# A change to a kernel

A Trainium2 kernel in Tile. Each change is traced through the code before it is run; then its result is given, and at the end why.

## The inputs

From the reference program:

~~~python
kernel_name = 'mk_gnn_preln_d1_gnn_r8_e49cb8'
_drawn_inputs = setup_inputs
def setup_inputs(seed: int=0):
    np.random.seed(seed)
    _w = jnp.asarray
    def _rec_inputs():
        import jax
        import jax.numpy as jnp
        _gk = jax.random.key(seed)
        x = -0.0003713 + 1 * jax.random.normal(jax.random.fold_in(_gk, 1), (6250, 256), jnp.float32)
        src = jax.random.randint(jax.random.fold_in(_gk, 2), (100000,), 0, 6250, jnp.int32)
        dst = jax.random.randint(jax.random.fold_in(_gk, 3), (100000,), 0, 6250, jnp.int32)
        _o = jnp.argsort(dst, stable=True)
        src = src[_o]
        dst = dst[_o]
        return (x, src, dst)
    x, src, dst = _rec_inputs()
    def _L0_gnn_setup():
        import jax, jax.numpy as jnp
        import numpy as np
        N = 6250
        E = 100000
        C = 256
        NOUT = 64
        NL = 4
        def _glorot(key, shape):
            fan_in, fan_out = (shape[-2], shape[-1])
            lim = np.sqrt(6.0 / (fan_in + fan_out)).astype(np.float32)
            return jax.random.uniform(key, shape, jnp.float32, -lim, lim)
        key = jax.random.key(seed)
        ks = jax.random.split(key, 16)
        inp = {'x': jax.random.normal(ks[0], (N, C), jnp.float32), 'src': jax.random.randint(ks[1], (E,), 0, N, jnp.int32), 'dst': jax.random.randint(ks[2], (E,), 0, N, jnp.int32), 'W1s': _glorot(ks[3], (NL - 1, C, C)), 'b1s': jax.random.normal(ks[4], (NL - 1, C), jnp.float32) * 0.01, 'W2s': _glorot(ks[5], (NL - 1, C, C)), 'b2s': jax.random.normal(ks[6], (NL - 1, C), jnp.float32) * 0.01, 'W3s': _glorot(ks[7], (NL - 1, C, C)), 'b3s': jax.random.normal(ks[8], (NL - 1, C), jnp.float32) * 0.01, 'cW1': _glorot(ks[9], (C, C)), 'cb1': jax.random.normal(ks[10], (C,), jnp.float32) * 0.01, 'cW2': _glorot(ks[11], (C, NOUT)), 'cb2': jax.random.normal(ks[12], (NOUT,), jnp.float32) * 0.01, 'cW3': _glorot(ks[13], (NOUT, C)), 'cb3': jax.random.normal(ks[14], (C,), jnp.float32) * 0.01}
        return inp
    _L0_gnn_all = _L0_gnn_setup()
    _L0_gnn_in = {k: v for k, v in _L0_gnn_all.items() if k in ('W1s', 'b1s', 'W2s', 'b2s', 'W3s', 'b3s', 'cW1', 'cb1', 'cW2', 'cb2', 'cW3', 'cb3')}
    del _L0_gnn_all
    return {'x': x, 'src': src, 'dst': dst, 'L0_gnn_W1s': _L0_gnn_in['W1s'], 'L0_gnn_b1s': _L0_gnn_in['b1s'], 'L0_gnn_W2s': _L0_gnn_in['W2s'], 'L0_gnn_b2s': _L0_gnn_in['b2s'], 'L0_gnn_W3s': _L0_gnn_in['W3s'], 'L0_gnn_b3s': _L0_gnn_in['b3s'], 'L0_gnn_cW1': _L0_gnn_in['cW1'], 'L0_gnn_cb1': _L0_gnn_in['cb1'], 'L0_gnn_cW2': _L0_gnn_in['cW2'], 'L0_gnn_cb2': _L0_gnn_in['cb2'], 'L0_gnn_cW3': _L0_gnn_in['cW3'], 'L0_gnn_cb3': _L0_gnn_in['cb3']}
def setup_inputs(seed=0):
    import zlib
    import numpy as np
    out = dict(_drawn_inputs(seed))
    spreads = {}
    factors = {'x': 36.531,
     'L0_gnn_b1s': 64.0,
     'L0_gnn_b2s': 39.015,
     'L0_gnn_b3s': 29.823,
     'L0_gnn_cb1': 200.0,
     'L0_gnn_cb2': 200.0,
     'L0_gnn_cb3': 200.0}
    for name, (base, spread) in spreads.items():
        noise = np.random.default_rng([zlib.crc32(name.encode()), seed]).standard_normal(out[name].shape)
        drawn = base * np.exp(spread * noise) if base else spread * noise
        out[name] = jnp.asarray(drawn.astype(out[name].dtype))
    for name, factor in factors.items():
        out[name] = (out[name] * factor).astype(out[name].dtype)
    return out
~~~

## The kernel

This version passes the check below. Parts that the changes do not touch are left out, as marked.

~~~python
from contextlib import ExitStack
import concourse.bass as bass
import concourse.tile as tile
from concourse import mybir
from concourse.masks import make_identity
from concourse._compat import with_exitstack
F32 = mybir.dt.float32
I32 = mybir.dt.int32
U8 = mybir.dt.uint8
F32R = mybir.dt.float32r
BF16 = mybir.dt.bfloat16
AF = mybir.ActivationFunctionType
OP = mybir.AluOpType
PSUM = bass.MemoryType.PSUM
DRAM = bass.MemoryType.DRAM
P = 128
# ... lines 17 to 36 left out
):
# ... lines 38 to 40 left out
    NLAYER = W1s.shape[0]
    NOUT = cW2.shape[1]
    EPS = 1e-5
    KC = C // P
    NT = -(-N // P)
# ... lines 46 to 52 left out
    GN = 4
    groups = [(t, min(GN, NT - t)) for t in range(0, NT, GN)]
    const = ctx.enter_context(tc.tile_pool(name="const", bufs=1))
# ... lines 56 to 67 left out
    lo = const.tile([P, NSLOT], F32, name="lo")
    off = const.tile([1, NSLOT], I32, name="off")
    slots = dram.tile([P * NSLOT, 1], I32, name="slots")
    tables = [dram.tile([N + 1, C], F32, name=f"table{l}") for l in range(NLAYER + 1)]
    for tb in tables:
        nc.scalar.dma_start(out=tb[N:N + 1, :], in_=zrow)
    def rows_io(ap, t0, n, sb, load):
        whole = n if t0 + n < NT or LAST == P else n - 1
        if whole:
            d = ap[t0 * P:(t0 + whole) * P, :].rearrange("(t p) c -> p t c", p=P)
            s = sb[:, :whole, :]
            nc.sync.dma_start(out=s if load else d, in_=d if load else s)
        if whole < n:
            d = ap[(t0 + whole) * P:N, :]
            s = sb[:LAST, whole, :]
            nc.sync.dma_start(out=s if load else d, in_=d if load else s)
    def load_x(pool, t0, n):
        xt = pool.tile([P, GN, C], F32, name="xt", bufs=3)
        if t0 + n == NT and LAST < P:
            nc.vector.memset(xt[:, n - 1, :], 0.0)
        rows_io(x, t0, n, xt, True)
        return xt
    acc3 = acc.rearrange("p (t c) -> p t c", c=C)
    def norm_relu(pool):
        for t0, n in groups:
            xt = load_x(pool, t0, n)
            for i in range(n):
                stats = pool.tile([P, nc.vector.BN_STATS_DIM], F32, name="stats")
                nc.vector.bn_stats(stats, xt[:, i, :])
# ... lines 97 to 99 left out
                nc.scalar.activation(std, mv[:, 1:2], AF.Sqrt, bias=eps)
# ... lines 101 to 103 left out
                nc.vector.tensor_scalar(h, xt[:, i, :], mv[:, 0:1], rstd[:, 0:1],
                                        op0=OP.subtract, op1=OP.mult)
                nc.scalar.activation(acc3[:, t0 + i, :], h, AF.Relu)
            rows_io(tables[0], t0, n, acc3[:, t0:t0 + n, :], False)
    with tc.tile_pool(name="prep", bufs=1) as prep, tc.tile_pool(
        name="norm", bufs=2
    ) as norm, tc.tile_pool(
        name="prep_ps", bufs=2, space=PSUM
    ) as pps, tc.tile_pool(name="prep_ps1", bufs=1, space=PSUM) as pps1:
# ... lines 113 to 146 left out
        before = prep.tile([P, P], F32, name="before")
        nc.vector.tensor_scalar(before, before_i, 0.0, None, op0=OP.is_gt)
# ... lines 149 to 153 left out
        for b in range(NB):
            nc.vector.tensor_scalar(eq[:, b, :], hi, float(b), None, op0=OP.is_equal,
                                    op1=OP.add, accum_out=cnt[:, b:b + 1])
# ... lines 157 to 159 left out
        nc.vector.tensor_scalar(tiles_i, tot, float(P - 1), None, op0=OP.add)
        nc.vector.tensor_scalar(tiles_i, tiles_i, 7, None, op0=OP.arith_shift_right)
        tiles = prep.tile([P, NB], F32, name="tiles")
        nc.vector.tensor_copy(tiles, tiles_i)
        ends = prep.tile([P, NB], F32, name="ends")
        nc.vector.tensor_tensor_scan(ends, ones_row[:, :NB], tiles, 0.0, op0=OP.mult, op1=OP.add)
        base = prep.tile([P, NB], F32, name="base")
        nc.vector.tensor_sub(base, ends, tiles)
        nc.vector.tensor_scalar(base, base, float(P), -1.0, op0=OP.mult, op1=OP.add)
        prior = pps1.tile([P, NB], F32, name="prior")
        nc.tensor.matmul(prior, before, cnt, start=True, stop=True)
# ... lines 171 to 174 left out
        nc.vector.tensor_scalar(tt_i[:NB], tot_t[:NB], float(P - 1), None, op0=OP.add)
# ... lines 176 to 180 left out
        first = prep.tile([P, 1], F32, name="first")
        nc.vector.tensor_copy(first[:NB], start_t[:NB])
        begun = prep.tile([P, NSLOT], F32, name="begun")
        nc.vector.tensor_scalar(begun[:NT], iota_t[:NT], first[:NT, 0:1], None, op0=OP.is_ge)
        for s in range(0, NSLOT, 512):
# ... lines 186 to 188 left out
            nc.vector.tensor_scalar(off[:, s:s + w], row[:, :w], -1.0, float(C),
                                    op0=OP.add, op1=OP.mult)
        rank = prep.tile([P, EC], F32, name="rank")
        nc.vector.memset(rank, 0.0)
        for b in range(NB):
            run = pps.tile([P, EC], F32, name="run")
            nc.vector.tensor_tensor_scan(run, ones_row, eq[:, b, :], base[:, b:b + 1],
                                         op0=OP.mult, op1=OP.add)
            nc.vector.copy_predicated(rank, eq[:, b, :], run)
        slot = prep.tile([P, EC], I32, name="slot")
# ... lines 199 to 201 left out
        nc.vector.tensor_scalar(slot, slot, 7, None, op0=OP.arith_shift_right)
        addr = prep.tile([P, EC], I32, name="addr")
        nc.vector.scalar_tensor_tensor(addr, lane, float(NSLOT), slot, op0=OP.mult, op1=OP.add)
        scatters = []
        for c in range(EC):
# ... lines 207 to 214 left out
            scatters.append(st.ins)
        norm_relu(norm)
        held = prep.tile([P, NSLOT], I32, name="held")
        ld = nc.sync.dma_start(out=held, in_=slots.rearrange("(p t) one -> p (t one)", p=P))
        for st in scatters:
            tc.add_manual_dep(
                ld.ins, st.name,
                mybir.DependencyInfo(mybir.DependencyClass.Sync, mybir.DependencyReason.DATA),
                reason="the scatters don't wait for each other",
            )
        nc.vector.tensor_scalar(idx, held, 7, None, op0=OP.arith_shift_right)
# ... lines 226 to 234 left out
    def load_b(name, ap):
# ... lines 236 to 238 left out
        with nc.allow_non_contiguous_dma(reason="a bias, by partition"):
# ... lines 240 to 246 left out
    layers = []
    for l in range(NLAYER):
        layers.append((
# ... lines 250 to 257 left out
    work = ctx.enter_context(tc.tile_pool(name="work", bufs=2))
    gath = ctx.enter_context(tc.tile_pool(name="gath", bufs=24))
    hots = ctx.enter_context(tc.tile_pool(name="hots", bufs=AHEAD + 4))
    ps_e = ctx.enter_context(tc.tile_pool(name="ps_e", bufs=3, space=PSUM))
    ps_m = ctx.enter_context(tc.tile_pool(name="ps_m", bufs=5, space=PSUM))
    def aggregate(table):
        rows, hot, at = {}, {}, {}
# ... lines 265 to 272 left out
        with tc.manual_schedule(engines={mybir.EngineType.DVE}):
            for j in range(AHEAD):
                ready(j)
            for j in range(NTILE):
                if j % GR == 0:
                    _, at = nc.values_load_multi_w_load_instructions(
# ... lines 279 to 284 left out
                nc.tensor.matmul(sums, hot.pop(j), rows.pop(j), start=True, stop=True)
                dest = acc[:, bass.ds(at[j % GR], C)]
                nc.vector.tensor_tensor(dest, dest, sums, OP.add)
    def dense(hin, k, w, b, m, width, name):
        mc = -(-m // P)
        mp = min(m, P)
        ht = work.tile([P, KC, GN * P], F32, name=name)
        for i in range(mc):
            ps = ps_m.tile([P, GN * P], F32, name="ps")
            for c in range(k):
                nc.tensor.matmul(ps[:mp, :width], w[:, c, i * P:i * P + mp], hin[:, c, :width],
                                 start=(c == 0), stop=(c == k - 1))
            nc.scalar.activation(ht[:mp, i, :width], ps[:mp, :width], AF.Relu, bias=b[:mp, i:i + 1])
        return ht
    def mlp(weights, mid, table):
        w1, b1, w2, b2, w3, b3 = weights
        for t0, n in groups:
            width = n * P
            ht = work.tile([P, KC, GN * P], F32, name="ht")
            for c in range(KC):
                ps = ps_m.tile([P, GN * P], F32, name="ps")
                for i in range(n):
                    nc.tensor.transpose(ps[:, i * P:(i + 1) * P],
                                        acc3[:, t0 + i, c * P:(c + 1) * P], ident)
                nc.vector.tensor_copy(ht[:, c, :width], ps[:, :width])
            h1 = dense(ht, KC, w1, b1, C, width, "h1")
            h2 = dense(h1, KC, w2, b2, mid, width, "h2")
            if table is None:
                xt = load_x(work, t0, n)
                nc.gpsimd.tensor_tensor(xt[:, :n, :], xt[:, :n, :],
                                        b3[:, None, :].to_broadcast([P, n, C]), OP.add)
                o = work.tile([P, GN, C], F32, name="o")
            for i in range(0, n, 2):
                m = min(2, n - i)
                ps = ps_m.tile([P, 2, C], F32, name="ps")
                for q in range(m):
                    cols = slice((i + q) * P, (i + q + 1) * P)
                    if table is None:
                        nc.tensor.matmul(ps[:, q, :], h2[:mid, 0, cols], w3, start=True, stop=True)
                    else:
                        for c in range(KC):
                            nc.tensor.matmul(ps[:, q, :], h2[:, c, cols], w3[:, c, :],
                                             start=(c == 0), stop=(c == KC - 1))
                if table is None:
                    nc.vector.tensor_tensor(o[:, i:i + m, :], ps[:, :m, :], xt[:, i:i + m, :], OP.add)
                else:
                    nc.vector.tensor_tensor(acc3[:, t0 + i:t0 + i + m, :], ps[:, :m, :],
                                            b3[:, None, :].to_broadcast([P, m, C]), OP.add)
            if table is None:
                rows_io(out, t0, n, o, False)
            else:
                rows_io(table, t0, n, acc3[:, t0:t0 + n, :], False)
    for l in range(NLAYER):
        aggregate(tables[l])
        mlp(layers[l], C, tables[l + 1])
    aggregate(tables[NLAYER])
    mlp(head, NOUT, None)
# ... lines 342 to 362 left out
):
# ... lines 364 to 366 left out
    NLAYER = W1s.shape[0]
    NOUT = cW2.shape[1]
    EPS = 1e-5
    KC = C // P
    NT = -(-N // P)
# ... lines 372 to 374 left out
    GSUB = 64 // GD
    HW = NT * GD
    W = 512
# ... lines 378 to 389 left out
    gone = [(0, 4), (4, 4), (8, 4), (12, 4), (16, 3), (44, 4), (48, 1)]
    panels = [(19, 3), (22, 4), (26, 4), (30, 4), (34, 3), (37, 3), (40, 4), (44, 4)]
    S0 = 2 * panels[0][0]
    assert gone[-2] == panels[-1] and sorted(
        b + i for b, n in gone[:-2] + gone[-1:] + panels for i in range(n)) == list(range(NT))
    NQ = len(gone)
    PW = 4 * T
    left = [T * sum(n for _, n in gone[:q]) for q in range(NQ + 1)]
    const = ctx.enter_context(tc.tile_pool(name="const", bufs=1))
    dram = ctx.enter_context(tc.tile_pool(name="dram", bufs=1, space=DRAM))
    ps_g = ctx.enter_context(tc.tile_pool(name="ps_g", bufs=1, space=PSUM))
    ps_m = ctx.enter_context(tc.tile_pool(name="ps_m", bufs=2, space=PSUM))
# ... lines 402 to 412 left out
    tables = [dram.tile([N, C], F32, name=f"table{l}") for l in range(NLAYER + 1)]
    w31d = [dram.tile([P, (KC + 1) * C], F32, name=f"w31_{l}") for l in range(NLAYER)]
    mats = [dram.tile([P, n, NT * P], U8, name=f"mat{p}") for p, (_, n) in enumerate(panels)]
    def rows_io(ap, t0, n, sb, load):
        whole = n if t0 + n < NT or LAST == P else n - 1
        if whole:
            d = ap[t0 * P:(t0 + whole) * P, :].rearrange("(t p) c -> p t c", p=P)
            s = sb[:, :whole, :]
            nc.sync.dma_start(out=s if load else d, in_=d if load else s)
        if whole < n:
            for r0, r1 in ((0, LAST // 16 * 16), (LAST // 16 * 16, LAST)):
                d = ap[(t0 + whole) * P + r0:(t0 + whole) * P + r1, :]
                s = sb[r0:r1, whole, :]
                nc.sync.dma_start(out=s if load else d, in_=d if load else s)
    def load_w(name, ap, pool, queue, **kw):
        k = ap.shape[0] // P
        w = pool.tile([P, k, ap.shape[1]], F32, name=name, **kw)
        queue.dma_start(out=w, in_=ap.rearrange("(k p) n -> p k n", p=P))
        return w
    def load_biases(pool):
        R = 3 * NLAYER + 2
# ... lines 434 to 441 left out
        bias = const.tile([P, KC, R], F32, name="bias")
        def turn():
            ps = ps_m.tile([P, W], F32, name="ps")
            for k in range(KC):
                nc.tensor.transpose(ps[:, k * R:(k + 1) * R], rows[:, k * P:(k + 1) * P],
                                    ident[:R, :R])
            nc.scalar.copy(bias, ps[:, :KC * R].rearrange("p (k r) -> p k r", k=KC))
        n = NLAYER + 1
        return turn, ([bias[:, :, l] for l in range(n)],
                      [bias[:, :, n + l] for l in range(NLAYER)] + [bias[:, :, R - 1]],
                      [bias[:, :, n + NLAYER + l] for l in range(NLAYER)])
    def fused(pool, w3_aps, w1_aps):
        loaded = []
        def load(l):
            if l < NLAYER:
                loaded.append((load_w("w3", w3_aps[l], pool, nc.scalar, bufs=2),
# ... lines 458 to 461 left out
        for l in range(NLAYER):
            w3, w1 = loaded[l]
            w3t = pool.tile([P, KC, C], F32, name="w3t", bufs=1)
            for k in range(KC):
                ps = ps_m.tile([P, W], F32, name="ps")
                for i in range(KC):
                    nc.tensor.transpose(ps[:, i * P:(i + 1) * P], w3[:, i, k * P:(k + 1) * P],
                                        ident)
                nc.scalar.copy(w3t[:, k, :], ps[:, :C])
# ... lines 471 to 474 left out
            for i in range(KC + 1):
                ps = ps_m.tile([P, W], F32, name="ps")
                for k in range(KC):
                    left = w3t[:, k, i * P:(i + 1) * P] if i < KC else b3b[:, k, :]
                    nc.tensor.matmul(ps[:, :C], left, w1[:, k, :], start=(k == 0),
                                     stop=(k == KC - 1))
                nc.scalar.copy(w[:, i, :], ps[:, :C])
# ... lines 482 to 493 left out
    def ask(n):
        for _ in range(min(n, len(asks))):
            to, e, at = asks.pop(0)
            got = nc.gpsimd.indirect_dma_start(
                out=to, out_offset=None, in_=e.rearrange("(o e) -> o e", o=1),
                in_offset=bass.IndirectOffsetOnAxis(ap=at, axis=1),
            )
            after(got, "edges are asked for a few at a time")
    def look(pool):
        firsts_i = pool.tile([1, EB], I32, name="near_i", bufs=1)
        with nc.allow_non_contiguous_dma(reason="each tile's first destination"):
            nc.sync.dma_start(out=firsts_i, in_=bass.AP(tensor=dst.tensor, offset=dst.offset,
                                                        ap=[[0, 1], [P, EB]]))
        FAR = 1 << 20
        run = pool.tile([P, EC + 1], I32, name="run", bufs=1)
        nc.gpsimd.memset(run, FAR)
# ... lines 510 to 522 left out
        nc.gpsimd.tensor_scalar(edge, edge, 0.5, None, op0=OP.add)
# ... lines 524 to 527 left out
        for h in range(2):
            e0, e1 = h * (EB // 2), EB // 2 if h == 0 else EB
            ps = ps_m.tile([P, W], F32, name="ps")
            nc.tensor.matmul(ps[:NSUB, :e1 - e0], ones[0:1, :NSUB], firsts[:, e0:e1],
                             start=True, stop=True)
            nc.vector.tensor_scalar(junk[:NSUB, e0:e1], ps[:NSUB, :e1 - e0], low[:NSUB, 0:1], None,
                                    op0=OP.is_lt, op1=OP.add, accum_out=half[:NSUB, h:h + 1])
        at = pool.tile([P, 1], F32, name="at_f", bufs=1)
        nc.vector.tensor_tensor(at[:NSUB], half[:NSUB, 0:1], half[:NSUB, 1:2], OP.add)
        nc.vector.tensor_scalar(at[:NSUB], at[:NSUB], -1.0, float(P), op0=OP.add, op1=OP.mult)
        nc.vector.tensor_scalar(at[:NSUB], at[:NSUB], 0.0, float(E - NEAR), op0=OP.max, op1=OP.min)
        at_i = pool.tile([P, 1], I32, name="at_i", bufs=1)
        nc.vector.tensor_copy(at_i[:NSUB], at[:NSUB])
# ... lines 541 to 547 left out
        for q, (b, _) in enumerate(gone):
# ... lines 549 to 561 left out
        for q in range(GSUB + 1):
            if q < DV:
                nc.vector.tensor_scalar(junk[:NSUB], near[:NSUB], float(GD * q), None,
                                        op0=OP.is_lt, op1=OP.add, accum_out=less[:NSUB, q:q + 1])
            else:
                nc.scalar.activation(junk2[:NSUB], near[:NSUB], AF.Sign, bias=edge[:NSUB, q:q + 1],
                                     accum_out=less[:NSUB, q:q + 1])
                yield
        nc.vector.tensor_scalar(less[:NSUB, DV:], less[:NSUB, DV:], -0.5, float(NEAR // 2),
                                op0=OP.mult, op1=OP.add)
        first = pool.tile([P, GSUB + 1], F32, name="first", bufs=1)
        nc.vector.tensor_scalar(first[:NSUB], less[:NSUB], at[:NSUB, 0:1], None, op0=OP.add)
        starts = pool.tile([NSUB, GSUB], I32, name="starts", bufs=1)
        nc.vector.tensor_scalar(starts, first[:NSUB, :GSUB], float(E - P), None, op0=OP.min)
        wd = pool.tile([P, GSUB, P], I32, name="wd", bufs=1)
        ws = pool.tile([P, GSUB, P], I32, name="ws", bufs=1)
        for q in range(GSUB):
            for w, e in ((wd, dst), (ws, src)):
                asks.append((w[:NSUB, q, :], e, starts[:, q:q + 1]))
# ... lines 581 to 583 left out
        some = pool.tile([P, NQ, PW], F32, name="rel", bufs=1)
        nc.vector.tensor_copy(both[:NSUB, 0:1], first[:NSUB, 0:1])
# ... lines 586 to 589 left out
        ps = ps_m.tile([P, W], F32, name="ps")
        for q in range(NQ):
            nc.tensor.matmul(ps[:PW, 2 * q:2 * q + 2], sel[:NSUB, q, :], both[:NSUB, :],
                             start=True, stop=True)
        spread = pool.tile([P, NQ, 2], F32, name="spread", bufs=1)
        nc.vector.tensor_copy(spread[:PW], ps[:PW, :2 * NQ].rearrange("p (q t) -> p q t", t=2))
        part = pool.tile([P, NQ], F32, name="part", bufs=1)
        nc.vector.scalar_tensor_tensor(part[:PW], spread[:PW, :, 1], float(-T), spread[:PW, :, 0],
                                       op0=OP.mult, op1=OP.add)
        for q, (b, _) in enumerate(gone):
            nc.vector.tensor_scalar(part[:PW, q:q + 1], part[:PW, q:q + 1], place[:PW, 0:1],
                                    float(T * P * b), op0=OP.add, op1=OP.add)
# ... lines 602 to 607 left out
        nc.vector.tensor_scalar(base[:PW], spread[:PW, :, 1], -1.0, None, op0=OP.add)
        gds = pool.tile([P, 2, NQ, P], I32, name="near_i", bufs=1)
        gd, gs = gds[:, 0], gds[:, 1]
        for q, (_, n) in enumerate(gone):
            for w, e in ((gd, dst), (gs, src)):
                asks.append((w[:n * T, q, :], e, from_i[:n * T, q:q + 1]))
        yield
        H = GSUB // 4
        for q0 in range(0, GSUB, H):
# ... lines 617 to 625 left out
            nc.vector.scalar_tensor_tensor(f[:NSUB], r[:NSUB], 1.0, hi[:NSUB],
                                           op0=OP.add, op1=OP.add)
# ... lines 628 to 634 left out
            for t, o in ((r, cT), (f, loT)):
                for i in range(0, H, 4):
                    ps = ps_m.tile([P, W], F32, name="ps")
                    for k in range(4):
                        nc.tensor.transpose(ps[:, k * NSUB:(k + 1) * NSUB], t[:NSUB, i + k, :],
                                            ident[:NSUB, :NSUB])
                    nc.scalar.copy(o[:, q0 + i:q0 + i + 4, :],
                                   ps[:, :4 * NSUB].rearrange("p (q s) -> p q s", q=4)[:, :, S0:])
# ... lines 643 to 646 left out
        for q, (_, n) in enumerate(gone):
# ... lines 648 to 652 left out
        for t, o in ((fd, rel), (fs, idx)):
            ps = ps_m.tile([P, W], F32, name="ps")
            for q, (_, n) in enumerate(gone):
                nc.tensor.transpose(ps[:, left[q]:left[q + 1]], t[:n * T, q, :],
                                    ident[:n * T, :n * T])
            if o is rel:
                nc.vector.tensor_scalar(o, ps[:, :left[NQ]], -1.0, None, op0=OP.add)
            else:
                nc.vector.tensor_copy(o, ps[:, :left[NQ]])
# ... lines 662 to 674 left out
        nc.vector.scalar_tensor_tensor(wrong[:NSUB, 2:3], first[:NSUB, GSUB:], float(E),
# ... lines 676 to 684 left out
        bad = ps_m.tile([P, W], F32, name="ps")
        nc.tensor.matmul(bad[:1, :4], ones[:, 0:1], wrong, start=True, stop=True)
        total = pool.tile([1, 1], F32, name="total", bufs=1)
        nc.vector.tensor_reduce(total, bad[:1, :4], axis=mybir.AxisListType.X, op=OP.add)
        nc.vector.tensor_scalar(good, total, 0.0, None, op0=OP.is_equal)
        yield
    def normed(pool, ps_t, ps_z):
# ... lines 692 to 698 left out
        def load(t0):
# ... lines 700 to 703 left out
            rows_io(x, t0, n, xs[t0], True)
        def moments(s):
# ... lines 706 to 710 left out
            if (i0 + n) % G == 0 or i0 + n == NT:
# ... lines 712 to 714 left out
                nc.scalar.activation(std[:, :m], mv[:, t0:t0 + m, 1], AF.Sqrt, bias=eps)
# ... lines 716 to 718 left out
        def scale(s):
            i0, n = pairs[s]
            h[s] = pool.tile([P, 2, C], F32, name="h", bufs=2)
            for i in range(i0, i0 + n):
                nc.scalar.activation(h[s][:, i - i0, :], xs[i // G * G][:, i % G, :], AF.Relu,
                                     bias=shift[:, i:i + 1], scale=rstd[:, i:i + 1])
        def turn(s):
            n = pairs[s][1]
            hs = h.pop(s)
            pt = ps_t.tile([P, W], F32, name="agg")
# ... lines 729 to 735 left out
        def times(s):
            n = pairs[s][1]
            t = ht.pop(s)
            zp[s] = ps_z.tile([P, W], F32, name="bp")
# ... lines 740 to 750 left out
        def low(s):
            i0, n = pairs[s]
            nc.vector.tensor_tensor(XY[:, i0:i0 + n, C:],
                                    zp.pop(s)[:, :n * C].rearrange("p (i c) -> p i c", c=C),
                                    XY[:, i0:i0 + n, :C].bitcast(F32), OP.subtract)
        def keep(s):
            i0, n = pairs[s]
            rows_io(tables[0], i0, n, zs.pop(s), False)
# ... lines 759 to 764 left out
        for s in range(len(pairs) + 5):
            if s % (G // 2) == 0 and s and s * 2 + 3 * G < NT:
                load(s * 2 + 3 * G)
            for lag, f in ((3, high), (0, scale), (1, turn), (2, times), (-G, moments), (3, low),
                           (5, keep)):
                if 0 <= s - lag < len(pairs) and (f is not moments or s - lag >= G):
                    f(s - lag)
            yield
    with tc.manual_schedule():
        with tc.tile_pool(name="prep", bufs=2) as prep, tc.tile_pool(
            name="ps_t", bufs=2, space=PSUM
        ) as ps_t, tc.tile_pool(name="ps_z", bufs=2, space=PSUM) as ps_z:
# ... lines 777 to 783 left out
            turn_biases, (b1, b2, b3) = load_biases(prep)
            ahead_w = fused(prep, [W3s[l] for l in range(NLAYER)],
                            [W1s[l + 1] for l in range(NLAYER - 1)] + [cW1])
# ... lines 787 to 794 left out
            for _ in range(2 * NLAYER):
# ... lines 796 to 804 left out
        work = ctx.enter_context(tc.tile_pool(name="work", bufs=1))
        mat = {}
        weights = {}
        def load_weights(l):
            w2 = load_w("w2", W2s[l] if l < NLAYER else cW2, work, nc.sync)
            if l < NLAYER:
                w3 = work.tile([P, KC + 1, C], F32, name="w3")
# ... lines 812 to 820 left out
        batches = [(p, s, q0) for p, (b0, n) in enumerate(panels)
                   for s in range(2 * b0, 2 * (b0 + n)) for q0 in range(0, GSUB, BATCH)]
# ... lines 823 to 838 left out
                lo = hots.tile([P, BATCH, P], BF16, name="lo", bufs=2)
                one_hot(lo, lanes, pairs[s][:, 1, q0:q0 + BATCH, :], P)
                hot[k] = [lo]
        def high_hot(hots, k):
            if k < len(batches):
# ... lines 844 to 846 left out
                hot[k].append(hi)
        def build(hots, ats, ps_b):
# ... lines 849 to 852 left out
            step = 0
            for k, (p, s, q0) in enumerate(batches):
                i, half = divmod(s - 2 * panels[p][0], 2)
                if half == 0 and q0 == 0:
                    at = ats.tile([P, NT, P], U8, name="at", bufs=2)
                lo, hi = hot.pop(k)
                if q0 == 0:
                    pair(hots, k + each)
                for q in range(0, BATCH, 2):
# ... lines 862 to 865 left out
                    bp = ps_b.tile([P, W], F32, name="bp")
# ... lines 867 to 871 left out
                    o = at[:, :, d:d + 2 * GD].rearrange("p h (i d) -> p h i d", i=2)
                    v = bp[:, :2 * HW].rearrange("p (i h d) -> p h i d", i=2, d=GD)
                    step += 1
                    if step % 4:
# ... lines 876 to 878 left out
                    if half and q0 + q + 2 == GSUB:
                        own = at[:, panels[p][0] + i, :]
                        nc.vector.tensor_tensor(own, own, ident, OP.add)
                        nc.sync.dma_start(out=mats[p][:, i, :], in_=at.rearrange("p h d -> p (h d)"))
                    yield
        CH = 7
        def fetch(l, p):
            n = panels[p][1]
            c = len(mat.setdefault((l, p), [])) * P
# ... lines 888 to 902 stand in the diff
            nc.scalar.copy(XY[:, j:j + m, :C], z[:, :m, :])
            later(1, lambda: nc.vector.tensor_tensor(XY[:, j:j + m, C:], z[:, :m, :],
                                                     XY[:, j:j + m, :C].bitcast(F32), OP.subtract))
        def reload(l, j):
            if (l, j) in used and (l, j) in kept and l < NLAYER:
                wanted.append((l, j))
                bring()
        def bring():
            while wanted and lent[0] < BACK:
                l, j = wanted.pop(0)
                lent[0] += 1
                z = work.tile([P, 1, C], F32, name="back", bufs=BACK)
                if j == NT - 1 and LAST < P:
                    nc.vector.memset(z, 0.0)
                rows_io(tables[l + 1], j, 1, z, True)
                def back(j=j, z=z):
                    split(j, 1, z)
                    later(1, given)
                later(5, back)
# ... lines 922 to 935 stand in the diff
                    h2.append(work.tile([P, KC, W], F32, name="h2"))
                ps = ps_m.tile([P, W], F32, name="ps")
# ... lines 938 to 945 stand in the diff
                if end:
                    xt = late.tile([P, 2, C], F32, name="xt", bufs=3)
                    if b0 + i + m == NT and LAST < P:
                        nc.vector.memset(xt[:, m - 1, :], 0.0)
                    rows_io(x, b0 + i, m, xt, True)
                    nc.vector.tensor_tensor(xt[:, :m, :], xt[:, :m, :],
                                            w3[1][:, None, :].to_broadcast([P, m, C]), OP.add)
                ps = ps_m.tile([P, W], F32, name="ps")
                for q in range(m):
                    nodes = slice((i + q) * P, (i + q + 1) * P)
                    o = ps[:, q * C:(q + 1) * C]
                    if end:
                        nc.tensor.matmul(o, h2[0][:mp, 0, nodes], w3[0], start=True, stop=True)
                    else:
                        for c in range(KC):
                            nc.tensor.matmul(o, h2[0][:, c, nodes], w3[:, c, :],
                                             start=(c == 0), stop=(c == KC - 1))
# ... lines 963 to 973 stand in the diff
                    blocks = range(b0 + i, b0 + i + m)
                    kept.update((l, j) for j in blocks)
                    if all((l, j) in used for j in blocks):
                        split(b0 + i, m, z)
                    else:
                        for j in blocks:
                            reload(l, j)
# ... lines 981 to 993 stand in the diff
                self.first = None
                self.end = ends[l] - TAIL
                self.blocks = [(b, n, i, left[q] + i * T)
                               for q, (b, n) in enumerate(gone) for i in range(n)
                               if l == 0 or (b, n) != panels[-1]]
                self.alone = {b + i for b, n, i, _ in self.blocks}
                self.visits = [(g, rounds) for g in range(len(self.blocks)) for rounds in VISITS[l > 0]]
                self.n = len(self.visits)
                self.rows = {}
                self.order = [(g, k, h) for g, rounds in self.visits for k in self.tiles(rounds)
                              for h in range(2)]
                self.upto = [0]
                for _, rounds in self.visits:
                    self.upto.append(self.upto[-1] + 2 * len(self.tiles(rounds)))
# ... lines 1008 to 1013 stand in the diff
            def send(self, upto):
                while self.sent < min(upto, len(self.order)):
                    g, k, h = self.order[self.sent]
                    t = gath.tile([P, C], F32, name="rows")
                    self.rows[g, h, k] = t
                    o = self.blocks[g][3] + h * TS + k
                    got = nc.gpsimd.indirect_dma_start(
                        out=t, out_offset=None, in_=tables[self.l][:, :],
                        in_offset=bass.IndirectOffsetOnAxis(ap=idx[:, o:o + 1], axis=0),
                    )
                    after(got, "rows are asked for evenly over a layer")
                    self.sent += 1
            def advance(self):
                if self.first is None:
# ... lines 1028 to 1035 stand in the diff
                g, rounds = self.visits[v]
                o = self.blocks[g][3]
                self.hots = {}
                for r in rounds:
                    hot = work.tile([P, 2, 2, Q], F32, name="hot", bufs=6)
                    for i, k in enumerate(ROUNDS[r]):
                        if k is not None:
                            self.hots[r, i] = hot[:, i, :, :]
                            nc.vector.tensor_tensor(
                                hot[:, i, :, :],
# ... lines 1046 to 1048 left out
            def add(self):
                v = self.done
                g, rounds = self.visits[v]
                b, n, i, _ = self.blocks[g]
# ... lines 1053 to 1057 left out
                for r in rounds:
                    for h in range(2):
                        for m, k in enumerate(ROUNDS[r]):
                            if k is not None:
# ... lines 1062 to 1065 left out
                self.done += 1
                if self.done < self.n:
                    self.one_hots(self.done)
                if end:
                    self.finish(b, n, i, self.sums)
            def finish(self, b, n, g, sums):
                u = work.tile([P, C], F32, name="u", bufs=1)
                nc.vector.tensor_tensor(u, XY[:, b + g, :C].bitcast(F32),
                                        XY[:, b + g, C:].bitcast(F32), OP.add)
                used.add((self.l, b + g, 0))
                if (self.l, b + g, 1) in used:
                    used.add((self.l, b + g))
                    reload(self.l, b + g)
                later(1, lambda: after(nc.vector.tensor_tensor(u, u, sums[:, :C], OP.add),
                                       "a full product stands behind the sums"))
                if g == 0:
                    self.h1 = work.tile([P, KC, W], F32, name="h1", bufs=2)
                h1 = self.h1
                def turn():
                    if g % 2 == 0:
                        self.pt = ps_g.tile([P, KC, 2 * P], F32, name="pt")
                    i = g % 2
                    for c in range(KC):
                        nc.tensor.transpose(self.pt[:, c, i * P:(i + 1) * P],
                                            u[:, c * P:(c + 1) * P], ident)
                    if i == 1 or g == n - 1:
                        for c in range(KC):
                            nc.scalar.activation(h1[:, c, (g - i) * P:(g + 1) * P],
# ... lines 1094 to 1101 stand in the diff
        units = [(0, -1, j) for j in range(PRE)] + [
# ... lines 1103 to 1109 stand in the diff
            beside = panels[p + 1][1] / 3 if l == 0 and p >= 0 else 0
            when.append(when[-1] + (panels[p][1] + 2 + beside if p >= 0 else 7))
        VISITS = [[[0, 1, 2], [3, 4, 5]], [[0, 1, 2], [3, 4, 5]]]
        layers = [Gathered(l) for l in range(NLAYER + 1)]
        ready, ring = [PRE], {}
        def prepare(u):
            while ready[0] < min(u, len(units)):
                l, p, j = units[ready[0]]
                if l and late is None:
                    return
                if j % CH == 0:
                    while len(mat.get((l, p), ())) < min(NT, j + 3 * CH):
                        fetch(l, p)
                    if j >= NT - 2 * CH and ready[0] + NT < len(units):
                        fetch(*units[ready[0] + NT][:2])
                n = panels[p][1]
                a = rings.tile([P, W], F32R, name="a")
                o = a[:, :n * P].rearrange("p (i d) -> p i d", i=n)
                if l == 0 or j % 2 == 0:
                    nc.scalar.copy(o, mat[l, p][j])
                else:
                    nc.vector.tensor_copy(o, mat[l, p][j])
                ring[ready[0]] = a
                ready[0] += 1
        def product(l, p, ps_a, beside):
            b0, n = panels[p]
            w = n * P
# ... lines 1137 to 1143 stand in the diff
                    goal = goals[u - PRE]
                    while built[0] < goal:
                        next(beside)
                        built[0] += 1
                a = ring.pop(u)
                for c in range(KC):
                    for half in range(2):
                        o = half * C + c * P
                        mm = nc.tensor.matmul(agg[c][:, :w], XY[:, j, o:o + P], a[:, :w],
# ... lines 1153 to 1155 left out
                if p == last[l]:
                    used.add((l, j, 1))
                    if (l, j, 0) in used or j not in layers[l].alone:
                        used.add((l, j))
                        reload(l, j)
            h1 = work.tile([P, KC, W], F32, name="h1", bufs=2)
            hurry = p == last[l]
            for c in range(KC):
                if hurry and c:
                    nc.vector.tensor_scalar(h1[:, c, :w], agg[c][:, :w], b1[l][:, c:c + 1], 0.0,
                                            op0=OP.add, op1=OP.max)
# ... lines 1167 to 1173 stand in the diff
        for l, p, j in units[PRE:PRE + NT * (last[0] + 1)]:
            need = GSUB * sum(n for _, n in panels[:p + 1])
            front = (GSUB * panels[p + 1][1]) * min(j + 1, NT - 2 * CH - 3) // (NT - 2 * CH - 3)
            even = GSUB * panels[0][1] + EARLY + (
                total - GSUB * panels[0][1] - EARLY) * (p * NT + j + 1) // ((last[0] + 1) * NT - 2)
            goals.append(min(total, max(need + front, even)))
        late = None
        chunks = ctx.enter_context(tc.tile_pool(name="chunks", bufs=1))
        with tc.tile_pool(name="hots", bufs=1) as hots, tc.tile_pool(
            name="ats", bufs=1
        ) as ats, tc.tile_pool(name="rings", bufs=AHEAD + 2) as rings, tc.tile_pool(
            name="gath", bufs=24
        ) as gath, tc.tile_pool(
            name="ps_a", bufs=2, space=PSUM
        ) as ps_a, tc.tile_pool(name="ps_b", bufs=2, space=PSUM) as ps_b:
            layers[0].begin(0)
            layers[0].send(layers[0].upto[1])
            beside = build(hots, ats, ps_b)
            while now[0] < PRE:
# ... lines 1193 to 1199 stand in the diff
                        fetch(0, 0)
            for p in range(last[0] + 1):
                product(0, p, ps_a, beside)
            assert next(beside, None) is None and built[0] == total
        late = ctx.enter_context(tc.tile_pool(name="late", bufs=1))
        rings = ctx.enter_context(tc.tile_pool(name="rings2", bufs=AHEAD + 6))
        gath = ctx.enter_context(tc.tile_pool(name="gath2", bufs=26))
        ps_a = ctx.enter_context(tc.tile_pool(name="ps_a2", bufs=4, space=PSUM))
# ... lines 1208 to 1215 stand in the diff
    ctx: ExitStack,
    tc: tile.TileContext,
    x: bass.AP,
    src: bass.AP,
    dst: bass.AP,
    W1s: bass.AP,
    b1s: bass.AP,
    W2s: bass.AP,
    b2s: bass.AP,
# ... lines 1225 to 1233 left out
):
# ... lines 1235 to 1239 left out
    done = nc.values_load(good[0:1, 0:1], min_val=0, max_val=1)
    with tc.If(done == 0):
# ... lines 1242 to 1246 left out
def kernel(**inputs):
# ... lines 1248 to 1252 left out
    for name in _INS:
        a = _np.ascontiguousarray(inputs[name])
        arrays[f"in_{name}_dram"] = a
        args.append(nc.dram_tensor(f"in_{name}_dram", a.shape, mybir.dt.from_np(a.dtype), kind="ExternalInput").ap())
    shape, dtype = _OUT
    args.append(nc.dram_tensor("out_0_dram", shape, mybir.dt.from_np(_np.dtype(dtype)), kind="ExternalOutput").ap())
# ... lines 1259 to 1262 left out
~~~

## The check

Each version is built for the chip and then run in the instruction-level simulator with its race detector on. The run must end, and the outputs must be finite and agree with the reference within bounds. A version can fail by a data race, a semaphore race, a deadlock, NaN or inf, wrong values, a read of memory that it has not written, or a refusal by the build. The simulator fills memory that was never written with NaN and refuses most reads of bytes that still belong to an earlier tile. Tile gives a tile its slot at its first write; tiles of one tag take their slots in the order in which the code first writes them, while other ready work may be reordered; a deadlock over slots is found when the kernel is built.

## Change 1, to the kernel above

~~~diff
--- before.py
+++ after.py
@@ -888,15 +888,26 @@
             at = chunks.tile([P, 4, CH * P], U8, name="at", bufs=5)
             nc.sync.dma_start(out=at[:, :n, :], in_=mats[p][:, :, c:c + CH * P])
             mat[l, p].extend(at[:, :n, j * P:(j + 1) * P] for j in range(CH))
-        due, now, free = [], [0], [0]
+        due, jobs, now, free = [], [], [0], [0]
         def later(n, fn):
             due.append((now[0] + n, fn))
-        def tick():
+        def job(first, last, fn, alone=False):
+            jobs.append((now[0] + first, now[0] + last, fn, alone))
+        def tick(layer):
             now[0] += 1
             run = [f for t, f in due if t <= now[0]]
             due[:] = [(t, f) for t, f in due if t > now[0]]
             for f in run:
                 f()
+            visit = layer.meets()
+            for task in list(jobs):
+                first, last, fn, alone = task
+                if first <= now[0] and (visit or last <= now[0]) and not (
+                        alone and now[0] < free[0]):
+                    jobs.remove(task)
+                    if alone:
+                        free[0] = now[0] + 4
+                    fn()
         used, kept, wanted, lent = set(), set(), [], [0]
         BACK = 3
         def split(j, m, z):
@@ -922,14 +933,12 @@
         def given():
             lent[0] -= 1
             bring()
-        def mlp(l, b0, n, h1, hurry):
+        def mlp(l, b0, n, h1, hurry, far):
             w = n * P
             end = l == NLAYER
             mid = NOUT if end else C
             mp = min(mid, P)
-            start = max(now[0] + (1 if hurry else FAR - 2), free[0])
-            apart = 4 if hurry else FAR + 2
-            free[0] = start + apart + (n + 1) // 2 + (1 if hurry else 2)
+            soon = 1 if hurry else 2
             h2 = []
             def second(i):
                 if i == 0:
@@ -938,8 +947,8 @@
                 for c in range(KC):
                     nc.tensor.matmul(ps[:mp, :w], weights[l][0][:, c, i * P:i * P + mp],
                                      h1[:, c, :w], start=(c == 0), stop=(c == KC - 1))
-                later(2, lambda: nc.scalar.activation(h2[0][:mp, i, :w], ps[:mp, :w], AF.Relu,
-                                                      bias=b2[l][:mp, i:i + 1]))
+                later(soon, lambda: nc.scalar.activation(h2[0][:mp, i, :w], ps[:mp, :w], AF.Relu,
+                                                         bias=b2[l][:mp, i:i + 1]))
             def third(i):
                 m = min(2, n - i)
                 w3 = weights[l][1]
@@ -963,11 +972,12 @@
                 v = ps[:, :m * C].rearrange("p (q c) -> p q c", c=C)
                 if end:
                     z = work.tile([P, 2, C], F32, name="zz", bufs=3)
-                    later(2, lambda: nc.vector.tensor_tensor(z[:, :m, :], v, xt[:, :m, :], OP.add))
-                    later(4, lambda: rows_io(out, b0 + i, m, z, False))
+                    later(soon, lambda: nc.vector.tensor_tensor(z[:, :m, :], v, xt[:, :m, :],
+                                                                OP.add))
+                    later(soon + 1, lambda: rows_io(out, b0 + i, m, z, False))
                     return
                 z = work.tile([P, 2, C], F32, name="zz", bufs=3)
-                later(2, lambda: nc.vector.tensor_tensor(
+                later(soon, lambda: nc.vector.tensor_tensor(
                     z[:, :m, :], v, w3[:, KC:, :].to_broadcast([P, m, C]), OP.add))
                 def store():
                     rows_io(tables[l + 1], b0 + i, m, z, False)
@@ -981,13 +991,22 @@
                     if sum(1 for k, _ in kept if k == l) == NT:
                         layers[l + 1].begin(now[0])
                         later(1, lambda: load_weights(l + 1))
-                later(3 - hurry, store)
-            def at(t, fn):
-                due.append((t, fn))
-            for i in range(-(-mid // P)):
-                at(start + i, lambda i=i: second(i))
-            for i in range(0, n, 2):
-                at(start + apart + i // 2, lambda i=i: third(i))
+                later(2 * soon - 1, store)
+            def seconds():
+                for i in range(-(-mid // P)):
+                    second(i)
+                if not hurry:
+                    job(far, far + SPAN, thirds, True)
+            def thirds():
+                for i in range(0, n, 2):
+                    third(i)
+            if hurry:
+                start = max(now[0] + 1, free[0])
+                free[0] = start + 4
+                due.append((start, seconds))
+                due.append((start + 2, thirds))
+            else:
+                job(far - 2, far - 2 + SPAN, seconds, True)
         class Gathered:
             def __init__(self, l):
                 self.l, self.sent, self.done = l, 0, 0
@@ -1008,6 +1027,10 @@
             @staticmethod
             def tiles(rounds):
                 return sorted({k for r in rounds for k in ROUNDS[r] if k is not None})
+            def meets(self):
+                t = when[min(now[0], len(units))]
+                return self.first is not None and self.done < self.n and t >= self.first + (
+                    self.upto[self.done + 1] - self.upto[1]) * self.pace
             def begin(self, t):
                 self.first = when[t] + LEAD
                 self.pace = (when[self.end] - self.first) / (self.upto[-1] - self.upto[1])
@@ -1028,8 +1051,7 @@
                     return
                 t = when[min(now[0], len(units))]
                 self.send(int((t - self.first + LEAD) / self.pace) + 1)
-                while self.done < self.n and t >= self.first + (
-                        self.upto[self.done + 1] - self.upto[1]) * self.pace:
+                while self.meets():
                     self.send(self.upto[self.done + 1])
                     self.add()
             def one_hots(self, v):
@@ -1094,8 +1116,12 @@
                                                  self.pt[:, c, :(i + 1) * P], AF.Relu,
                                                  bias=b1[self.l][:, c:c + 1])
                     if g == n - 1:
-                        mlp(self.l, b, n, h1, b == gone[-1][0])
-                later(2 if b == gone[-1][0] else FAR, turn)
+                        mlp(self.l, b, n, h1, b == gone[-1][0], far)
+                far = FAR - 2 if b == self.blocks[-2][0] else FAR
+                if b == gone[-1][0]:
+                    later(2, turn)
+                else:
+                    job(far - 2, far - 2 + SPAN, turn)
         EARLY = 8
         PRE = (GSUB * panels[0][1] + EARLY) // 2
         last = [len(panels) - 1 - (l == 0) for l in range(NLAYER + 1)]
@@ -1103,7 +1129,7 @@
             (l, p, j) for l in range(NLAYER + 1) for p in range(last[l] + 1) for j in range(NT)]
         sums = ps_g.tile([P, W], F32, name="sums")
         LEAD, TAIL = 100, 8
-        FAR = 7
+        FAR, SPAN = 7, 6
         ends = [PRE + NT * sum(k + 1 for k in last[:l + 1]) for l in range(NLAYER + 1)]
         when = [0.0]
         for l, p, _ in units:
@@ -1137,7 +1163,7 @@
             agg = [ps_a.tile([P, W], F32, name="agg") for _ in range(KC)]
             for j in range(NT):
                 u = now[0]
-                tick()
+                tick(layers[l])
                 layers[l].advance()
                 prepare(u + 1 + (AHEAD if l == 0 else AHEAD + 2))
                 if beside is not None:
@@ -1167,7 +1193,7 @@
                 else:
                     nc.scalar.activation(h1[:, c, :w], agg[c][:, :w], AF.Relu,
                                          bias=b1[l][:, c:c + 1])
-            mlp(l, b0, n, h1, hurry)
+            mlp(l, b0, n, h1, hurry, FAR)
         load_weights(0)
         total = GSUB * sum(n for _, n in panels)
         built, goals = [0], []
@@ -1193,7 +1219,7 @@
                 for _ in range(2):
                     next(beside)
                     built[0] += 1
-                tick()
+                tick(layers[0])
                 layers[0].advance()
                 if built[0] == GSUB * panels[0][1]:
                     for _ in range(3):
@@ -1208,8 +1234,8 @@
         for l in range(1, NLAYER + 1):
             for p in range(last[l] + 1):
                 product(l, p, ps_a, None)
-        while due:
-            tick()
+        while due or jobs:
+            tick(layers[NLAYER])
             layers[NLAYER].advance()
 @with_exitstack
 def kernel_body(
~~~

### Trace

1. The diff, in order.
 - `tick(layer)` gains a list `jobs`. A job runs at the first tick from `first` on that a visit meets, or from `last` on. `alone` jobs also wait for `now[0] >= free[0]`, then set `free[0] = now[0] + 4`.
 - `mlp` takes `far` and drops the reservation `free[0] = start + apart + ...`.
 - `second`, `third` and the store use lags from `soon`, shorter when `hurry`. They touch tags `h2`, `zz` and PSUM `ps`.
 - `seconds` and `thirds` become two separate jobs, or fixed ticks when `hurry`.
 - `meets` is factored out of `advance`.
 - `finish` makes `turn` a job, which touches `pt` and `h1`.
 - `SPAN = 6` is added, the `tick` callers pass a layer, and the tail loop drains `jobs`.

2. Does `meets` change `advance`? Its expression is the old loop condition with a test of `self.first`. `begin` sets `pace` together with `first`, and the `and` stops early while `first` is None. Index `upto[done+1]` is guarded by `done < n`. This part is equivalent.

3. Can the drain loop stop early or spin? Every job has a finite `last`, and `free[0]` lies only 4 ahead of some past tick. `when[min(now[0], len(units))]` bounds the index. A job that creates another keeps `jobs` non-empty. It ends.

4. Are the shorter lags ordered? `later(soon, ...)` writes `h2` from `ps` one or two ticks after `seconds`. In the hurry case `thirds` stands at `start + 2` and the activations at `start + 1`, so the reads follow the writes in the code. Before the last layer `z` is written at `soon` and stored at `2 * soon - 1`: for soon 1 both are at +1, appended in the order add, store, and `run` keeps list order. For soon 2 the add is at +2 and the store at +3. These close.

5. Which slots does an MLP hold? `h2.append(work.tile([P, KC, W], F32, name="h2"))` comes from `work`, opened with `bufs=1`: one slot. `ps_m` has `bufs=2`, tag `ps`. `seconds` with mid = 256 writes two `ps` tiles, each read only by an activation that writes `h2`. `thirds` reads `h2` by matmuls into further `ps` tiles. So another MLP's `seconds` must not come before the first's `thirds`.

6. Did something keep them apart before? Yes: `free[0] = start + apart + (n + 1) // 2 + 2`, with apart = 9, passed the thirds. For n = 4 that is start + 13. Now `seconds` sets only `now + 4`, while `job(far, far + SPAN, thirds, True)` cannot run before 7 ticks (5 with the shortened far). From tick +4 to at least +7 another `seconds` is allowed. The question is whether one falls there.

7. Numbers. N = 6250 gives NT = 49, KC = 2, NLAYER = 3. Take layer 1, with ticks counted from its first unit. Panels have n = 3,4,4,4,3,3,4,4, and a unit costs n + 2, as `beside` is 0. Panel boundaries in cost are 245, 539, 833, 1127, 1372, 1617, 1911, 2205, at ticks 49, 98, 147 and so on. Layer 0's last product ends at tick 0. Its hurry MLP has seconds at 1, thirds at 3 and the store at 4, which calls `begin`. So `first` = 4*5 + 100 = 120. The end is 8 ticks short: 2205 - 48 = 2157.

8. Blocks for l > 0: 4+4+4+4+3+1 = 20, so 40 visits. `ROUNDS` is left out. With equal visits one takes 2037/39 = 52.2. The first group finishes at visit 7: 120 + 365.6 = 485.6, tick 49 + 240.6/6, so 90. An unequal split of 0.6 to 0.4 moves this to about tick 88, so the result hardly depends on the hidden line.

9. `turn` of block 3 is job [95, 101]. Visit 8 falls at 537.7, tick 98, and `turn` runs there and calls `mlp`: `seconds` is job [103, 109]. Product (1, 1) also ends at tick 98 and calls `mlp(l, b0, n, h1, hurry, FAR)`: `seconds` again [103, 109]. Visit 9 is at 589.9, tick 107. The first `seconds` runs there and sets free = 111; its `thirds` is job [114, 120]. The other `seconds` is held until tick 111 and then runs, its `last` being past. `thirds` of the first comes at 114 at the earliest.

10. Is it an accident of those ticks? With the finish near 89, the gathered `seconds` lies within about 99 to 111 and the product's from 103 on. Distances beyond 7 are needed both ways, and extending to `last` widens the need to 13. Almost any placement overlaps. Layers 2 and 3 repeat much the same pattern. The second group, finishing near tick 159, is clear: the product's seconds come by 158 and its thirds near 168, the group's seconds near 177.

11. Does the overlap close a cycle? Call the MLPs A and B. At tick 111 PE writes B's two `ps` tiles. At 113 ScalarE must write B's `h2`, whose only slot is held by A's `h2` until A's third matmuls have read it. Those matmuls need a `ps` slot, and tiles of the tag are taken in code order, so B's two `ps` tiles must be released first. Their only readers are the activations that write B's `h2`. Thus: B's activation waits for A's thirds, and A's thirds wait for B's activation. The kernel stands inside `tc.manual_schedule()`, so the order written is kept, and a deeper ring of `a` tiles does not help. With the written order kept, neither engine can step around the blocked instruction.

12. Other slots, briefly. `h1` has two; with A and B both waiting both are held, and they are freed by the seconds. `zz` has three and is written from `thirds` only. `pt` is written at odd or last g and read in the same `turn`. None of these comes earlier with a certain fault.

13. Weighing: the single `h2` slot with the shortened reservation gives a slot cycle on the computed schedule, met while building. It comes before any value or race question. The remaining doubt is in the left-out `ROUNDS`, which the estimate in step 8 tolerates. The forecast is a deadlock over `h2` and `ps`.

Verdict before the run: it deadlocks (chance of passing: 10 in 100).

### Result

The version deadlocked.

~~~text
DeadlockException: Deadlock detected!
Tile h2_3276 (needed by I-3335, InstActivation from kernel.py::950) is waiting for a slot of tag 'h2' (without tag= or offset=, a tile's tag is its name) of pool 'work' (bufs=1); all of that tag's slots are held by h2_3147.
Tile bp_3400 (needed by I-3401, InstMatmult from kernel.py::868) is waiting for a slot of tag 'bp' (without tag= or offset=, a tile's tag is its name) of pool 'ps_b' (bufs=2); all of that tag's slots are held by bp_3368, bp_3394.
Tile lo_3414 (needed by I-3415, InstTensorTensor from kernel.py::832) is waiting for a slot of tag 'lo' (without tag= or offset=, a tile's tag is its name) of pool 'hots' (bufs=2); all of that tag's slots are held by lo_3366, lo_3392.
If the tiles on a line above must be live at the same time, raise bufs= for their tag or give some of them another tag.
  line 1285, in kernel: with tile.TileContext(nc) as tc:
~~~

## Trying a fix

Steps 6 and 11 found this fault: `h2_3276`, needed by activation I-3335, waits for the one slot held by `h2_3147`. Lines `bp_3400` and `lo_3414` place it in layer 0, behind that wait. Exclusion must run from `seconds` through `thirds`, including `hurry` calls.

~~~diff
--- before.py
+++ after.py
@@ -889,5 +889,5 @@
             nc.sync.dma_start(out=at[:, :n, :], in_=mats[p][:, :, c:c + CH * P])
             mat[l, p].extend(at[:, :n, j * P:(j + 1) * P] for j in range(CH))
-        due, jobs, now, free = [], [], [0], [0]
+        due, jobs, now, free, taken = [], [], [0], [0], []
         def later(n, fn):
             due.append((now[0] + n, fn))
@@ -904,5 +904,5 @@
                 first, last, fn, alone = task
                 if first <= now[0] and (visit or last <= now[0]) and not (
-                        alone and now[0] < free[0]):
+                        alone and now[0] < free[0] or alone == 2 and taken):
                     jobs.remove(task)
                     if alone:
@@ -994,18 +994,19 @@
                 later(2 * soon - 1, store)
             def seconds():
+                taken.append(b0)
                 for i in range(-(-mid // P)):
                     second(i)
-                if not hurry:
+                if hurry:
+                    later(2, thirds)
+                else:
                     job(far, far + SPAN, thirds, True)
             def thirds():
                 for i in range(0, n, 2):
                     third(i)
+                taken.clear()
             if hurry:
-                start = max(now[0] + 1, free[0])
-                free[0] = start + 4
-                due.append((start, seconds))
-                due.append((start + 2, thirds))
+                job(1, 1, seconds, 2)
             else:
-                job(far - 2, far - 2 + SPAN, seconds, True)
+                job(far - 2, far - 2 + SPAN, seconds, 2)
         class Gathered:
             def __init__(self, l):
~~~

`taken` keeps every other `seconds` out until the holder's `thirds` has been written, while `free` still leaves four ticks for the `ps` readers. No tile or byte is added. The risk is lateness: an MLP marked `hurry` may wait about ten ticks, so the next layer begins later and `h1`, with two slots, is held longer. The counted gaps leave room for both, but `ROUNDS` is not printed and another slot cycle may have been hidden. Chance of passing: 77 in 100.

The patched version passed the check.

The pass confirms that excluding a second `seconds` until `thirds` is enough for the check; the patched version was not run on a chip. The patch cures the fault and gives up `hurry`'s reserved start. "`free` still leaves four ticks for the `ps` readers" is false for `hurry`: `later(2, thirds)` leaves two. "About ten ticks" is no bound: the holder's `thirds` may come 13 ticks after its `seconds`, with 4 more after that.

## Why change 1 failed

The deciding rule is that tiles of a tag take slots in written order and a full tag waits; it comes from the stated slot rule and the message. Before the change, `free[0] = start + apart + (n + 1) // 2 + ...` kept the next MLP's start behind the previous one's thirds. In the change the hurry branch also waited only for `free[0]`, so its `seconds` could fall in the same gap.

On a chip. The build stops while the instructions are being ordered, so no program exists and nothing reaches a chip.

The trace in hindsight. Step 6 decided it: 4 ticks reserved against thirds at least 7 (or 5) later, with one `h2` slot. The arithmetic of steps 7 to 9 holds from its starting point, but that overlap is in layer 1. The message's `bp` and `lo` belong to layer 0, which the trace never counted, and PE stood at `bp`, not at the `ps` of step 11. Whether layer 1 would also stop is not run, and which two MLPs met is not named.

Step 3 is false in "`free[0]` lies only 4 ahead of some past tick": the hurry branch adds 4 to `start`, which may itself be the old `free[0]`, so it can lie further ahead. It is still finite, and the drain loop still ends.

Step 12 is false in "`pt` is written at odd or last g and read in the same `turn`": every turn transposes into `pt`, and only odd or last g reads it, so an even, non-last g is read a turn later.

Step 7 is likely false in "The store at 4, which calls `begin`". `begin` waits until all NT blocks are in `kept`, and with about equal visits layer 0's gathered group (44, 4) has its `seconds` at tick -8 and its `thirds` job at [-3, 3]. No visit is left to meet that job, and the hurry MLP's `free[0]` holds it to tick 5, so `begin` comes near tick 8 and `first` is near 140. The two MLPs of layer 1 still overlap then.

Step 8 leaned on the omitted `ROUNDS`. The failing result shows that an overlap of this kind deadlocks the build, and the patched version, which rules out the overlap, passed.

To carry over. When a fixed reservation between two-stage jobs is replaced by a shorter one, compare it with the latest tick at which the second stage may run, and check every tile held across the gap against its slot count, starting with the first layer and its extra work on the same engines.
